# A change to a kernel

A Trainium2 kernel in raw Bass. Each change is traced through the code before it is run; then its result is given, and at the end why.

## The inputs

From the reference program:

~~~python
kernel_name = 'mk_decoder_postln_d1_seqx_r8_07e46f'
~~~

The reference program's inputs, by name, type and shape:

~~~text
x: float32 [4, 256, 256]
ctx_1024: float32 [4, 256, 128]
L0_attn_w_qkv: float32 [6144, 256]
L0_attn_w_o: float32 [256, 2048]
L0_xattn_Wq: float32 [128, 128]
L0_xattn_bq: float32 [128]
L0_xattn_Wk: float32 [128, 128]
L0_xattn_bk: float32 [128]
L0_ffn_weight: float32 [256, 256]
L0_ffn_gate_w: float32 [8, 256]
L0_ffn_A_w: float32 [8, 16, 256]
L0_ffn_B_w: float32 [8, 256, 16]
~~~

## The kernel

This version passes the check below. Parts that the changes do not touch are left out, as marked.

~~~python
from contextlib import ExitStack
import concourse.bass as bass
from concourse import mybir
F32 = mybir.dt.float32
F32R = mybir.dt.float32r
ALU = mybir.AluOpType
ACT = mybir.ActivationFunctionType
AX = mybir.AxisListType
P = 128
BATCH, SEQ, DM = 4, 256, 256
HEADS, HD, WINDOW = 16, 128, 64
CTX = 128
EXPERTS, RANK = 8, 16
LORA_ALPHA = 16.0
EPS = 1e-5
SCALE = float(HD) ** -0.5
TOK = BATCH * SEQ
KT = DM // P
TILES = TOK // P
GROUPS = HEADS // 2
SLOTS = 4
HALVES = BATCH // 2
PASS = GROUPS * 2 // SLOTS
UNITS = HALVES * PASS * SLOTS
LAST_IT = HALVES * PASS - 1
PAIR = 2 * SEQ
S0 = SEQ // 2
S1 = SEQ - WINDOW
SW = S0 + S1
FW = DM + EXPERTS + EXPERTS * RANK
PIECE = 512
QK_H0, QK_H1, WV, WO = range(4)
WARM_UP = 13
LOADED = 16
def build(nc, x_nat, x_T, ctx_T, w_qk, w_v, w_o, cross_wT, ffn_T, lora_bT,
          rope_cos, rope_sin, score_mask, identity, below, out):
    ctx = ExitStack()
    with ctx:
        def sb(name, shape, dt=F32):
            return ctx.enter_context(nc.sbuf_tensor(name, shape, dt))
        def bank(name):
            return ctx.enter_context(nc.psum_tensor(name, [P, 512], F32))
        def sem(name):
            return ctx.enter_context(nc.semaphore(name))
        x_hi = sb("x_hi", [P, KT, TOK], F32R)
        x_lo = sb("x_lo", [P, KT, TOK], F32R)
        acc = sb("acc", [P, TILES, DM])
        stage = sb("stage", [P, 4, PIECE])
        ff_sb = sb("ff_sb", [P, 2, 2, FW])
# ... lines 50 to 72 left out
        xq_w, xk_w, xbias = cross_w[:, 0:CTX], cross_w[:, CTX:2 * CTX], cross_w[:, 2 * CTX:]
        ffn_w = sb("ffn_w", [P, KT, FW])
        lora_b = sb("lora_b", [P, DM])
        tri = sb("tri", [P, EXPERTS * EXPERTS])
        nmin = sb("nmin", [P, 2, 2])
        carrier = sb("carrier", [1, 2 * SLOTS])
        rsum = sb("rsum", [P, 2, 2])
        rinv = sb("rinv", [P, 2, 2])
        xmax = sb("xmax", [P, BATCH, 2])
        xsum = sb("xsum", [P, BATCH, 2])
        xinv = sb("xinv", [P, BATCH, 2])
        stats = sb("stats", [P, TILES, 6])
        moments = sb("moments", [P, 3, TILES, 2])
        veps = sb("veps", [P, 3, TILES])
        rstd = sb("rstd", [P, 3, TILES])
        power = sb("power", [P, 2])
        nlmax = sb("nlmax", [P, TILES])
        lexp = sb("lexp", [P, TILES, EXPERTS])
        before = sb("before", [P, TILES, EXPERTS, 2, EXPERTS])
        rank = sb("rank", [P, TILES * EXPERTS])
        chosen = sb("chosen", [P, TILES, EXPERTS])
        gsum = sb("gsum", [P, TILES])
        ginv = sb("ginv", [P, TILES])
        x_first = rope[:, 0:2, :]
        x_second = energy[:, 0:2, :, :].rearrange("p a b n -> p a (b n)")
        ctx_sb = kr[:, :, :].rearrange("p a n -> p (a n)")
        flat_vals = vals[:, :, :, :, :].rearrange("p a b c n -> p (a b c n)")
        xq_sb, xk_sb = flat_vals[:, 0:TOK], flat_vals[:, TOK:2 * TOK]
        def x1_T(part):
            i, n = part
            return energy[:, i // 2 % 2, :, i % 2 * P:(i % 2 + n) * P]
        def x2_T(part):
            i, n = part
            return energy[:, 2 + i // 2 % 2, :, i % 2 * P:(i % 2 + n) * P]
        def ff(part):
            i, n = part
            return ff_sb[:, i // 2 % 2, i % 2:i % 2 + n, :]
        def lora_t(part):
            i, n = part
            return lora[:, 0, i // 2 % 2, i % 2 * P:(i % 2 + n) * P].rearrange("p (m n) -> p m n", n=P)
        def lora_tT(part):
            i, n = part
            return lora[:, 1, i // 2 % 2, i % 2 * P:(i % 2 + n) * P]
        def rows(part):
            i, n = part
            return acc[:, i:i + n, :]
        def residual_in_bank(part):
            return part[0] >= 4
        def end(part):
            return part[0] + part[1]
# ... lines 123 to 127 left out
        last_banks_T = [bank_t[0], bank_t[1], bank_t[0], bank_t[1]]
        bank_y = dict(zip(range(4, TILES), last_banks))
        bank_x1T = {0: bank_t[1], 2: bank_t[1]} | dict(zip(range(4, TILES), last_banks_T))
        bank_xm = {0: bank_q, 2: bank_q} | bank_y
        bank_x2T = {0: bank_t[0], 2: bank_k} | dict(zip(range(4, TILES), last_banks_T))
        bank_ff = {0: bank_s, 2: [bank_q, bank_k]} | {i: [bank_x2T[i]] for i in range(4, TILES)}
        bank_lT = {0: bank_t[0], 2: bank_k} | dict(zip(range(4, TILES), last_banks_T))
        bank_f = {0: bank_q, 2: bank_q} | bank_y
        ctx_in = [sem(f"ctx_in{i}") for i in range(2)]
        xT_in, tab_in, ffn_in = (sem(n) for n in ("xT_in", "tab_in", "ffn_in"))
        piece_in = [sem(f"piece_in{i}") for i in range(4)]
        hi_done = [sem(f"hi_done{i}") for i in range(4)]
        lo_done = [sem(f"lo_done{i}") for i in range(4)]
        xhi_done, x_split = sem("xhi_done"), sem("x_split")
        xT2_in = sem("xT2_in")
        zeroed = sem("zeroed")
        xproj_ready, xproj_copied = sem("xproj_ready"), sem("xproj_copied")
        energy_ready, xmax_done, xexp_done, xinv_done, energy_done = (
            sem(n) for n in ("energy_ready", "xmax_done", "xexp_done", "xinv_done", "energy_done"))
        mix_ready, mix_copied = sem("mix_ready"), sem("mix_copied")
        q_ready, k_ready, v_ready, v_copied = (sem(n) for n in ("q_ready", "k_ready", "v_ready", "v_copied"))
        q_scaled, k_scaled, q_rotated, k_rotated = (
            sem(n) for n in ("q_scaled", "k_scaled", "q_rotated", "k_rotated"))
        scores_ready, masked_done, exp_done, rinv_done, probs_done = (
            sem(n) for n in ("scores_ready", "masked_done", "exp_done", "rinv_done", "probs_done"))
        t_ready, t_copied, o_ready = sem("t_ready"), sem("t_copied"), sem("o_ready")
        head_hi_done, head_done = sem("head_hi_done"), sem("head_done")
        last_y_ready = sem("last_y_ready")
        y_ready, y_added = sem("y_ready"), sem("y_added")
        ln_moments = [sem(f"ln_moments{i}") for i in range(3)]
        ln_stats, ln_veps = sem("ln_stats"), sem("ln_veps")
        ln_rstd = [sem(f"ln_rstd{i}") for i in range(3)]
        x1_done, x1T_ready, x1T_copied = sem("x1_done"), sem("x1T_ready"), sem("x1T_copied")
        xm_ready, x2_summed, x2_done, x2T_ready, x2T_copied = (
            sem(n) for n in ("xm_ready", "x2_summed", "x2_done", "x2T_ready", "x2T_copied"))
        ff_ready, ff_copied, base_done, lmax_done, lexp_done, gate_step, lora_done = (
            sem(n) for n in ("ff_ready", "ff_copied", "base_done", "lmax_done", "lexp_done", "gate_step",
                             "lora_done"))
        lT_ready, lT_copied, f_ready, x3_summed, x3_done = (
            sem(n) for n in ("lT_ready", "lT_copied", "f_ready", "x3_summed", "x3_done"))
        out_done = sem("out_done")
        loop_half = [0]
        def back(it, slot, n):
            turns, slot = divmod(slot - n, SLOTS)
            return (it + turns if turns else it), slot
        def present(it, slot, n):
            return not isinstance(it, int) or 0 <= SLOTS * it + slot - n < UNITS
        def first(it):
            return isinstance(it, int) and it == 0
        def half_of(it):
            return it // PASS if isinstance(it, int) else loop_half[0]
        def group_of(it, slot):
            return it * 2 + (slot // 2 - GROUPS * half_of(it))
        def wait(eng, semaphore, it, slot, each, plus):
            value = it * (each * SLOTS) + (each * slot + plus)
            if not isinstance(value, int) or value > 0:
                eng.wait_ge(semaphore, value)
        def wait_piece(eng, semaphore, it, slot, each=1):
            eng.wait_ge(semaphore, it * (2 * each) + each * (slot // 2 + 1))
        def all_steps(eng, step):
            for slot in range(SLOTS):
                step(0, slot)
            loop_half[0] = 0
            with eng.Fori(1, PASS) as it:
                for slot in range(SLOTS):
                    step(it, slot)
            for slot in range(SLOTS):
                step(PASS, slot)
            loop_half[0] = 1
            with eng.Fori(PASS + 1, 2 * PASS - 1) as it:
                for slot in range(SLOTS):
                    step(it, slot)
            for slot in range(SLOTS):
                step(LAST_IT, slot)
        B0, B1 = (0, 2), (2, 2)
        T4, T5, T6, T7 = ((i, 1) for i in range(4, TILES))
        def first_of_second_half(it, slot):
            return isinstance(it, int) and it == PASS and slot == 0
        def last(it, slot, n):
            return isinstance(it, int) and it == LAST_IT and slot == n
        def staged(piece):
            if piece == WV:
                return stage[:, piece, :].rearrange("p (k n) -> p k n", k=KT)
            return stage[:, piece, :]
        def weight_part(piece, it, slot, part):
            if piece == WV:
                return (v_hi, v_lo)[part][:, :, bass.ds(group_of(it, slot) * (2 * HD), 2 * HD)]
            if piece == WO:
                return (o_hi, o_lo)[part][:, bass.ds(group_of(it, slot) * (2 * DM), 2 * DM)]
            return (qk_hi, qk_lo)[part][:, piece, :, :, :].rearrange("p a k n -> p (a k n)")
        block = ctx.enter_context(nc.Block())
        @block.sync
        def _(sp):
            def load(piece, n, g):
                src = (w_qk[g, :, 0:PIECE], w_qk[g, :, PIECE:2 * PIECE], w_v[g, :, :], w_o[g, :, :])[piece]
                if not isinstance(n, int) or n:
                    sp.wait_ge(lo_done[piece], n)
                sp.dma_start(stage[:, piece, :], src).then_inc(piece_in[piece], 16)
            sp.dma_start(ctx_sb[:, 0:PAIR], ctx_T[:, 0:PAIR]).then_inc(ctx_in[0], 16)
            sp.dma_start(cross_w[:, :], cross_wT).then_inc(ctx_in[0], 16)
            sp.dma_start(ctx_sb[:, PAIR:2 * PAIR], ctx_T[:, PAIR:2 * PAIR]).then_inc(ctx_in[1], 16)
            sp.dma_start(x_first, x_T[:, :, 0:PAIR]).then_inc(xT_in, 16)
            load(QK_H0, 0, 0)
            sp.dma_start(cosT[:, :], rope_cos).then_inc(tab_in, 16)
            sp.dma_start(sinT[:, :], rope_sin).then_inc(tab_in, 16)
            load(QK_H1, 0, 0)
            load(WV, 0, 0)
            sp.dma_start(mask[:, :], score_mask).then_inc(tab_in, 16)
            sp.dma_start(ident[:, :], identity).then_inc(tab_in, 16)
            load(WO, 0, 0)
            sp.dma_start(acc[:, :, :], x_nat).then_inc(y_added, LOADED)
            sp.dma_start(ffn_w[:, :, :], ffn_T).then_inc(ffn_in, 16)
            sp.dma_start(lora_b[:, :], lora_bT).then_inc(ffn_in, 16)
            sp.dma_start(tri[:, :], below).then_inc(ffn_in, 16)
            load(QK_H0, 1, 1)
            load(QK_H1, 1, 1)
            load(WV, 1, 1)
            sp.wait_ge(mix_ready, BATCH)
            sp.dma_start(x_second, x_T[:, :, PAIR:2 * PAIR]).then_inc(xT2_in, 16)
            load(QK_H0, 2, 2)
            load(WO, 1, 1)
            with sp.Fori(2, GROUPS - 1) as n:
                load(QK_H1, n, n)
                load(WV, n, n)
                load(QK_H0, n + 1, n + 1)
                load(WO, n, n)
            load(QK_H1, GROUPS - 1, GROUPS - 1)
            load(WV, GROUPS - 1, GROUPS - 1)
            load(QK_H0, GROUPS, 0)
            load(WO, GROUPS - 1, GROUPS - 1)
            with sp.Fori(0, GROUPS - 1) as g:
                load(QK_H1, g + GROUPS, g)
                load(QK_H0, g + (GROUPS + 1), g + 1)
            load(QK_H1, 2 * GROUPS - 1, GROUPS - 1)
            for part in (B0, B1, T4, T5, T6, T7):
                sp.wait_ge(x3_done, end(part))
                sp.dma_start(out[:, part[0]:end(part), :], rows(part)).then_inc(out_done, 16)
            sp.wait_ge(out_done, 16 * 6)
        @block.tensor
        def _(pe):
            def three_passes(dst, w, x, first, last):
                for n, (a, b) in enumerate(((0, 0), (0, 1), (1, 0))):
                    mm = pe.matmul(dst, w[a], x[b], start=first and n == 0, stop=last and n == 2)
                return mm
            def project(dst, what, it, slot):
                pair, j = half_of(it), slot % 2
                for k in range(KT):
                    mm = three_passes(dst[:, :], (qk_hi[:, j, what, k, :], qk_lo[:, j, what, k, :]),
                                      (x_hi[:, k, pair * PAIR:(pair + 1) * PAIR],
                                       x_lo[:, k, pair * PAIR:(pair + 1) * PAIR]), k == 0, k == KT - 1)
                return mm
            def q_project(it, slot):
                wait_piece(pe, lo_done[slot % 2], it, slot)
                wait(pe, q_scaled, it, slot, 1, 0)
                project(bank_q, 0, it, slot).then_inc(q_ready, 1)
            def k_project(it, slot):
                wait(pe, k_scaled, it, slot, 1, 0)
                project(bank_k, 1, it, slot).then_inc(k_ready, 1)
            def v_project(it, slot):
                if half_of(it) == 0:
                    wait_piece(pe, lo_done[WV], it, slot)
                if first(it):
                    wait(pe, v_copied, it, slot, 1, 0)
                else:
                    wait(pe, y_added, it, slot, 1, LOADED - 3)
                for m in range(2):
# ... lines 294 to 310 left out
            def transposes(it, slot):
                for b in range(2):
                    wait(pe, probs_done, it, slot, 2, b + 1)
                    wait(pe, t_copied, it, slot, 2, b - 1)
                    t, p = bank_t[b], probs[:, b, :]
                    pe.transpose(t[:, 0:P], p[:, 0:P], ident[:, :])
                    pe.transpose(t[:, P:P + WINDOW], p[0:WINDOW, P:2 * P], ident[0:WINDOW, 0:WINDOW])
                    pe.transpose(t[:, P + WINDOW:SW], p[:, 2 * P:3 * P], ident[:, :]).then_inc(t_ready, 1)
# ... lines 319 to 330 left out
            def add_residual(part, bank, stop):
                return pe.matmul(bank[:, 0:DM], ident[:, :], acc[:, part[0], :], start=False, stop=stop)
            def last_out_project(part):
                i = part[0]
                pe.wait_ge(head_done, UNITS)
                c = (i - 4) * P
                for j in range(2):
                    o = ((GROUPS - 1) * 2 + j) * DM
                    mm = three_passes(bank_y[i][:, 0:DM],
                                      (head_hi[:, 2 + j, c:c + P], head_lo[:, 2 + j, c:c + P]),
                                      [w[:, o:o + DM] for w in (o_hi, o_lo)], j == 0, False)
                pe.wait_ge(y_added, LOADED + UNITS - 5 + i // 2)
                add_residual(part, bank_y[i], True).then_inc(last_y_ready, 1)
            def out_project(it, slot):
                pair, b = divmod(slot, 2)
# ... lines 346 to 348 left out
                if present(it, slot, -3):
                    wait(pe, v_copied, *back(it, slot, -3), 1, 1)
                else:
                    wait(pe, y_added, it, slot, 1, LOADED)
                for m in range(2):
# ... lines 354 to 360 left out
            def step(it, slot):
                if last(it, slot, 2):
                    pe.wait_ge(x2_summed, end(B0))
                if first_of_second_half(it, slot):
                    pe.wait_ge(x_split, 2)
                q_project(it, slot)
                k_project(it, slot)
                if last(it, slot, 1):
                    x1_transposes(B0)
                if last(it, slot, 3):
                    x1_transposes(B1)
                    lora_transposes(B0)
                if last(it, slot, 2):
                    x2_transposes(B0)
                if first(it) and slot == 0:
                    cross_energy()
                if first(it) and slot == 1:
                    cross_transposes()
                if present(it, slot, 1):
                    v_project(*back(it, slot, 1))
                if last(it, slot, 2):
                    pe.wait_ge(masked_done, 2 * (UNITS - 3))
                    feed_forward(B0)
                if last(it, slot, 1):
                    pe.wait_ge(x1T_copied, end(B0))
                if last(it, slot, 3):
                    pe.wait_ge(x1T_copied, end(B1))
                    pe.wait_ge(lT_copied, end(B0))
                if present(it, slot, 2):
                    transposes(*back(it, slot, 2))
                if first(it) and slot == 1:
                    pe.wait_ge(mix_copied, BATCH)
                if last(it, slot, 1):
                    pe.wait_ge(q_scaled, UNITS - 2)
                    cross_mix(B0)
                if last(it, slot, 2):
                    pe.wait_ge(ff_copied, end(B0))
                if last(it, slot, 3):
                    pe.wait_ge(q_scaled, UNITS)
                    lora_add(B0)
                if present(it, slot, 1):
                    scores(*back(it, slot, 1))
                if present(it, slot, 2):
                    attend(*back(it, slot, 2))
                if present(it, slot, 4):
                    out_project(*back(it, slot, 4))
            def cross_project():
                for n in range(4):
                    pe.wait_ge(ctx_in[n // 2], (32, 16)[n // 2])
                    w, o = (xq_w, xk_w)[n % 2], (n // 2) * PAIR
                    pe.matmul(proj_bank[n][:, :], w[:, :], ctx_sb[:, o:o + PAIR],
                              start=True, stop=True).then_inc(xproj_ready, 1)
# ... lines 413 to 431 left out
            def transpose_part(part, dst):
                i, n = part
                for k in range(KT):
                    for m in range(n):
                        c = (k * n + m) * P
                        mm = pe.transpose(dst[:, c:c + P], acc[:, i + m, k * P:(k + 1) * P], ident[:, :])
                return mm
            def x1_transposes(part):
                pe.wait_ge(x1_done, end(part))
                transpose_part(part, bank_x1T[part[0]]).then_inc(x1T_ready, part[1])
            def cross_mix(part):
# ... lines 443 to 452 left out
            def x2_transposes(part):
                pe.wait_ge(x2_done, end(part))
                transpose_part(part, bank_x2T[part[0]]).then_inc(x2T_ready, part[1])
# ... lines 456 to 465 left out
            def last_gates(part):
                pe.wait_ge(x2T_copied, end(part))
                for k in range(KT):
                    mm = pe.matmul(bank_x2T[part[0]][:, DM:FW], x2_T(part)[:, k, :], ffn_w[:, k, DM:FW],
                                   start=(k == 0), stop=(k == KT - 1))
                mm.then_inc(ff_ready, 1)
            def last_dense(part):
                for k in range(KT):
                    pe.matmul(bank_f[part[0]][:, 0:DM], x2_T(part)[:, k, :], ffn_w[:, k, 0:DM],
                              start=(k == 0), stop=False)
                add_residual(part, bank_f[part[0]], False)
            def lora_transposes(part):
                i, n = part
                pe.wait_ge(lora_done, end(part))
                for m in range(n):
                    mm = pe.transpose(bank_lT[i][:, m * P:(m + 1) * P], lora_t(part)[:, m, :], ident[:, :])
                mm.then_inc(lT_ready, n)
            def lora_add(part):
                i, n = part
                pe.wait_ge(lT_copied, end(part))
                for m in range(n):
                    mm = pe.matmul(bank_f[i][:, m * DM:(m + 1) * DM], lora_tT(part)[:, m * P:(m + 1) * P],
                                   lora_b[:, :], start=not residual_in_bank(part), stop=True)
                mm.then_inc(f_ready, n)
# ... lines 490 to 497 left out
            transposes(LAST_IT, 2)
            pe.wait_ge(x3_summed, end(B0))
            cross_mix(B1)
            v_project(LAST_IT, 3)
# ... lines 502 to 529 left out
            last_gates(T5)
            pe.wait_ge(ff_copied, end(T4))
            x2_transposes(T6)
            last_dense(T5)
            pe.wait_ge(ff_copied, end(T5))
            x2_transposes(T7)
            last_gates(T6)
            last_dense(T6)
            pe.wait_ge(ff_copied, end(T6))
            lora_transposes(T4)
            last_gates(T7)
            lora_add(T4)
            last_dense(T7)
            pe.wait_ge(ff_copied, end(T7))
            lora_transposes(T5)
            lora_add(T5)
# ... lines 546 to 550 left out
        def _(dve):
            def q_scale(it, slot):
                rotate(it, slot, q_ready, q_rotated, bank_q, 0).then_inc(q_scaled, 1)
            def k_scale(it, slot):
                rotate(it, slot, k_ready, k_rotated, bank_k, 2).then_inc(k_scaled, 1)
            def rotate(it, slot, ready, rotated, src, n):
                wait(dve, ready, it, slot, 1, 1)
                wait(dve, rotated, it, slot, 1, 0)
                h = HD // 2
                dve.tensor_tensor(rope[:, n, :], src[:, :], cosT[:, :], ALU.mult)
                dve.tensor_tensor(rope[0:h, n + 1, :], src[h:HD, :], sinT[h:HD, :], ALU.mult)
                return dve.tensor_tensor(rope[h:HD, n + 1, :], src[0:h, :], sinT[0:h, :], ALU.mult)
            def mask_and_max(it, slot):
                for b in range(2):
# ... lines 565 to 571 left out
            def normalise(it, slot):
                for b in range(2):
                    wait(dve, exp_done, it, slot, 2, b + 1)
                    dve.reciprocal(rinv[:, b, :], rsum[:, b, :]).then_inc(rinv_done, 1)
                    wait(dve, rinv_done, it, slot, 2, b + 1)
                    dve.tensor_scalar(probs[:, b, 0:S0], probs[:, b, 0:S0], rinv[:, b, 0:1], None, ALU.mult)
                    dve.tensor_scalar(probs[:, b, P + WINDOW:], probs[:, b, P + WINDOW:], rinv[:, b, 1:2],
                                      None, ALU.mult).then_inc(probs_done, 1)
            def head_low(it, slot):
                wait(dve, head_hi_done, it, slot, 1, 1)
                dve.tensor_tensor(head_lo[:, slot, :], bank_o[:, :], head_hi[:, slot, :].bitcast(F32),
                                  ALU.subtract).then_inc(head_done, 1)
            def add_output(it, slot):
                wait(dve, y_ready, it, slot, 1, 1)
                wait(dve, y_added, it, slot, 1, LOADED)
                sums = rows((4 * half_of(it) + 2 * (slot % 2), 2)).rearrange("p m n -> p (m n)")
                dve.tensor_tensor(sums, bank_vy[:, :], sums, ALU.add).then_inc(y_added, 1)
            def cross_max(b):
                dve.wait_ge(energy_ready, b + 1)
                dve.tensor_reduce(xmax[:, b, :], proj_bank[b][:, :].rearrange("p (m n) -> p m n", m=2),
                                  AX.X, ALU.max, negate=True).then_inc(xmax_done, 1)
            def cross_normalise(b):
# ... lines 594 to 596 left out
                for m in range(2):
                    last = dve.tensor_scalar(energy[:, b, m, :], energy[:, b, m, :], xinv[:, b, m:m + 1],
                                             None, ALU.mult)
                last.then_inc(energy_done, 1)
            def split_x_first():
                dve.wait_ge(xT_in, 16)
                dve.tensor_copy(x_hi[:, :, 0:PAIR], x_first).then_inc(xhi_done, 1)
                dve.wait_ge(xhi_done, 1)
                dve.tensor_tensor(x_lo[:, :, 0:PAIR], x_first, x_hi[:, :, 0:PAIR].bitcast(F32),
                                  ALU.subtract).then_inc(x_split, 1)
            def step(it, slot):
                q_scale(it, slot)
                k_scale(it, slot)
                if first(it) and slot == 0:
                    for b in range(BATCH):
                        cross_max(b)
                    for b in range(BATCH):
                        cross_normalise(b)
                if present(it, slot, 1):
                    mask_and_max(*back(it, slot, 1))
                if last(it, slot, 0):
                    norm_sums(0, B0)
                    norm_sums(0, B1)
                if last(it, slot, 1):
                    ln2_sums(B0)
                if last(it, slot, 2):
                    gating(B0)
                if last(it, slot, 3):
                    ln3_sums(B0)
                if present(it, slot, 1):
                    normalise(*back(it, slot, 1))
                if last(it, slot, 0):
                    norm_apply(0, B0, x1_done)
                if last(it, slot, 1):
                    norm_apply(1, B0, x2_done)
                if present(it, slot, 4):
                    add_output(*back(it, slot, 4))
                if present(it, slot, 2):
                    head_low(*back(it, slot, 2))
                if last(it, slot, 1):
                    norm_apply(0, B1, x1_done)
                if last(it, slot, 3):
                    norm_apply(2, B0, x3_done)
            counted = 0
            def summed(part, m):
                return bank_y[m][:, 0:DM] if residual_in_bank(part) else acc[:, m, :]
            def norm_sums(norm, part):
                nonlocal counted
                i, n = part
                for m in range(i, i + n):
# ... lines 647 to 649 left out
                for m in range(i, i + n):
                    last = dve.bn_aggr(moments[:, norm, m, :], stats[:, m, :])
                last.then_inc(ln_moments[norm], n)
            def norm_apply(norm, part, done):
                dve.wait_ge(ln_rstd[norm], end(part))
                for m in range(part[0], end(part)):
                    dve.tensor_scalar(acc[:, m, :], summed(part, m), moments[:, norm, m, 0:1],
                                      rstd[:, norm, m:m + 1], ALU.subtract, ALU.mult).then_inc(done, 1)
            def last_sums(norm, part, ready, value):
                dve.wait_ge(ready, value)
                norm_sums(norm, part)
            def ln2_sums(part):
                i, n = part
                dve.wait_ge(x1_done, end(part))
                dve.wait_ge(xm_ready, end(part))
                dve.tensor_tensor(rows(part), bank_xm[i][:, 0:n * DM].rearrange("p (m n) -> p m n", m=n),
# ... lines 666 to 668 left out
            gates = 0
            def counted_gate(instruction):
                nonlocal gates
                gates += 1
                instruction.then_inc(gate_step, 1)
                return gates
            def gating(part):
                (i, n), e8, z = part, EXPERTS, end(part)
                f = ff(part)
                logit = f[:, :, DM:DM + e8]
                dve.wait_ge(ff_copied, z)
                dve.tensor_reduce(nlmax[:, i:z], logit, AX.X, ALU.max, negate=True).then_inc(lmax_done, n)
                for t in range(i, z):
                    other = logit[:, t - i, :].unsqueeze(1).to_broadcast([P, e8, e8])
                    mine = logit[:, t - i, :].unsqueeze(2).to_broadcast([P, e8, e8])
                    larger, equal = before[:, t, :, 0, :], before[:, t, :, 1, :]
                    compared = counted_gate(dve.tensor_tensor(equal, other, mine, ALU.is_equal))
                    dve.tensor_tensor(larger, other, mine, ALU.is_gt)
                    dve.wait_ge(gate_step, compared)
                    made = counted_gate(dve.tensor_tensor(
                        equal, equal, tri[:, :].rearrange("p (e f) -> p e f", f=e8), ALU.mult))
                dve.wait_ge(gate_step, made)
                made = counted_gate(dve.tensor_reduce(
                    rank[:, i * e8:z * e8], before[:, i:z, :, :, :].rearrange("p m e t f -> p (m e) (t f)"),
                    AX.X, ALU.add))
                dve.wait_ge(lexp_done, z)
                dve.wait_ge(gate_step, made)
                for t in range(i, z):
                    made = counted_gate(dve.scalar_tensor_tensor(
                        chosen[:, t, :], rank[:, t * e8:(t + 1) * e8], 1.5, lexp[:, t, :], ALU.is_lt, ALU.mult,
                        accum_out=gsum[:, t:t + 1]))
                dve.wait_ge(gate_step, made)
                made = counted_gate(dve.reciprocal(ginv[:, i:z], gsum[:, i:z]))
                dve.wait_ge(gate_step, made)
                for t in range(i, z):
                    dve.scalar_tensor_tensor(lora_t(part)[:, t - i, :].rearrange("p (e r) -> p e r", e=e8),
                                             f[:, t - i, DM + e8:FW].rearrange("p (e r) -> p e r", e=e8),
                                             ginv[:, t:t + 1],
                                             chosen[:, t, :].unsqueeze(2).to_broadcast([P, e8, RANK]),
                                             ALU.mult, ALU.mult).then_inc(lora_done, 1)
            def ln3_sums(part):
                i, n = part
                dve.wait_ge(base_done, end(part))
                dve.wait_ge(f_ready, end(part))
                dve.tensor_tensor(rows(part), bank_f[i][:, 0:n * DM].rearrange("p (m n) -> p m n", m=n),
                                  rows(part), ALU.add).then_inc(x3_summed, n)
                dve.wait_ge(x3_summed, end(part))
                norm_sums(2, part)
            for b in range(2):
                dve.memset(probs[:, b, P:P + WINDOW], 0.0).then_inc(zeroed, 1)
            dve.memset(power[:, :], -0.5).then_inc(zeroed, 1)
            split_x_first()
            dve.wait_ge(x_split, 1)
            dve.wait_ge(tab_in, 64)
            all_steps(dve, step)
            mask_and_max(LAST_IT, 3)
            normalise(LAST_IT, 3)
            ln2_sums(B1)
            head_low(LAST_IT, 2)
            norm_apply(1, B1, x2_done)
            add_output(LAST_IT, 0)
            head_low(LAST_IT, 3)
            add_output(LAST_IT, 1)
            last_sums(0, T4, last_y_ready, 1)
            last_sums(0, T5, last_y_ready, 2)
            norm_apply(0, T4, x1_done)
            last_sums(0, T6, last_y_ready, 3)
            norm_apply(0, T5, x1_done)
            last_sums(0, T7, last_y_ready, 4)
            norm_apply(0, T6, x1_done)
            norm_apply(0, T7, x1_done)
            last_sums(1, T4, xm_ready, end(T4))
            gating(B1)
            norm_apply(1, T4, x2_done)
            last_sums(1, T5, xm_ready, end(T5))
            last_sums(1, T6, xm_ready, end(T6))
            norm_apply(1, T5, x2_done)
            last_sums(1, T7, xm_ready, end(T7))
            norm_apply(1, T6, x2_done)
            norm_apply(1, T7, x2_done)
            gating(T4)
            ln3_sums(B1)
            gating(T5)
            norm_apply(2, B1, x3_done)
            last_sums(2, T4, f_ready, end(T4))
            gating(T6)
            norm_apply(2, T4, x3_done)
            last_sums(2, T5, f_ready, end(T5))
            gating(T7)
            norm_apply(2, T5, x3_done)
            last_sums(2, T6, f_ready, end(T6))
            last_sums(2, T7, f_ready, end(T7))
            norm_apply(2, T6, x3_done)
            norm_apply(2, T7, x3_done)
        @block.scalar
        def _(act):
            def weight_high(piece, it, slot):
                wait_piece(act, piece_in[piece], it, slot, 16)
                if piece in (QK_H0, QK_H1):
                    wait(act, k_ready, it, slot, 1, -1)
                act.activation(weight_part(piece, it, slot, 0), staged(piece), ACT.Copy).then_inc(hi_done[piece], 1)
            def copy_probs(it, slot):
                for b in range(2):
                    wait(act, t_ready, it, slot, 2, b + 1)
                    wait(act, o_ready, it, slot, 2, b - 1)
                    act.activation(probs_T[:, b, :], bank_t[b][:, 0:SW], ACT.Copy).then_inc(t_copied, 1)
            def head_high(it, slot):
                wait(act, o_ready, it, slot, 2, 2)
                if not first(it):
                    wait(act, y_added, it, 2 * (slot // 2), 1, LOADED - 2)
                act.activation(head_hi[:, slot, :], bank_o[:, :], ACT.Copy).then_inc(head_hi_done, 1)
            def exps(it, slot):
                for b in range(2):
                    wait(act, masked_done, it, slot, 2, b + 1)
                    wait(act, t_ready, it, slot, 2, b - 1)
                    act.activation(probs[:, b, 0:S0], masked[:, b, 0:S0], ACT.Exp, bias=nmin[:, b, 0:1],
                                   scale=-1.0, accum_out=rsum[:, b, 0:1])
                    act.activation(probs[:, b, P + WINDOW:], masked[:, b, S0:SW], ACT.Exp, bias=nmin[:, b, 1:2],
                                   scale=-1.0, accum_out=rsum[:, b, 1:2]).then_inc(exp_done, 1)
            def copy_values(it, slot):
                pair, b = divmod(slot, 2)
                wait(act, v_ready, it, slot, 1, 1)
                wait(act, o_ready, it, 2 * pair, 2, -4)
                act.activation(vals[:, pair, b, :, :].rearrange("p m n -> p (m n)"), bank_vy[:, :],
                               ACT.Copy).then_inc(v_copied, 1)
            def step(it, slot):
                if present(it, slot, -1):
                    ahead = back(it, slot, -1)
                    weight_high(ahead[1] % 2, *ahead)
                if half_of(it) == 0:
                    weight_high((WV, WO)[slot % 2], it, slot)
                if last(it, slot, 1):
                    copy_x1T(B0)
                if last(it, slot, 3):
                    copy_x1T(B1)
                    copy_loraT(B0)
                if last(it, slot, 2):
                    copy_x2T(B0)
                if first(it) and slot == 2:
                    act.wait_ge(xT2_in, 16)
                    act.activation(x_hi[:, :, PAIR:2 * PAIR], x_second, ACT.Copy).then_inc(xhi_done, 1)
                if first(it) and slot == 0:
                    cross_exps()
                if first(it) and slot == 1:
                    copy_mix()
                if present(it, slot, 1):
                    copy_values(*back(it, slot, 1))
                if last(it, slot, 2):
                    copy_ff(B0)
                if present(it, slot, 2):
                    copy_probs(*back(it, slot, 2))
                if present(it, slot, 1):
                    exps(*back(it, slot, 1))
                if last(it, slot, 2):
                    gate_exps(B0)
                if present(it, slot, 2):
                    head_high(*back(it, slot, 2))
            def cross_exps():
                for b in range(BATCH):
                    act.wait_ge(xmax_done, b + 1)
                    for m in range(2):
                        last = act.activation(energy[:, b, m, :], proj_bank[b][:, m * SEQ:(m + 1) * SEQ], ACT.Exp,
                                              bias=xmax[:, b, m:m + 1], accum_out=xsum[:, b, m:m + 1])
                    last.then_inc(xexp_done, 1)
            def copy_mix():
                for b in range(BATCH):
                    act.wait_ge(mix_ready, b + 1)
                    act.activation(mix_T[:, b, :, :].rearrange("p k n -> p (k n)"), proj_bank[b][:, :],
                                   ACT.Copy).then_inc(mix_copied, 1)
            def add_bias(n):
                act.wait_ge(xproj_ready, n + 1)
                act.wait_ge(ctx_in[0], 32)
                dst, o = (xq_sb, xk_sb)[n % 2], (n // 2) * PAIR
                act.activation(dst[:, o:o + PAIR], proj_bank[n][:, :], ACT.Identity,
                               bias=xbias[:, n % 2:n % 2 + 1]).then_inc(xproj_copied, 1)
            def copy_T(src, dst, part, copied):
                n = part[1] * P
                act.activation(dst, src[:, 0:KT * n].rearrange("p (k n) -> p k n", k=KT),
                               ACT.Copy).then_inc(copied, part[1])
            def copy_x1T(part):
                act.wait_ge(x1T_ready, end(part))
                copy_T(bank_x1T[part[0]], x1_T(part), part, x1T_copied)
            def copy_x2T(part):
                act.wait_ge(x2T_ready, end(part))
                copy_T(bank_x2T[part[0]], x2_T(part), part, x2T_copied)
            def copy_ff(part):
                o = DM if residual_in_bank(part) else 0
                for m in range(part[1]):
                    act.wait_ge(ff_ready, part[0] + m + 1)
                    act.activation(ff(part)[:, m, o:FW], bank_ff[part[0]][m][:, o:FW],
                                   ACT.Copy).then_inc(ff_copied, 1)
            def gate_exps(part):
                act.wait_ge(lmax_done, end(part))
                for m in range(part[1]):
                    i = part[0] + m
                    act.activation(lexp[:, i, :], ff(part)[:, m, DM:DM + EXPERTS], ACT.Exp,
                                   bias=nlmax[:, i:i + 1]).then_inc(lexp_done, 1)
            def copy_loraT(part):
                act.wait_ge(lT_ready, end(part))
                act.activation(lora_tT(part), bank_lT[part[0]][:, 0:part[1] * P],
                               ACT.Copy, scale=LORA_ALPHA).then_inc(lT_copied, part[1])
            add_bias(0)
            weight_high(QK_H0, 0, 0)
            for n in (1, 2, 3):
                add_bias(n)
            act.wait_ge(zeroed, 3)
            all_steps(act, step)
            copy_probs(LAST_IT, 2)
            exps(LAST_IT, 3)
            copy_values(LAST_IT, 3)
            head_high(LAST_IT, 2)
            copy_probs(LAST_IT, 3)
            head_high(LAST_IT, 3)
            copy_x2T(B1)
            copy_x1T(T4)
            copy_x1T(T5)
            copy_ff(B1)
            copy_x1T(T6)
            copy_x1T(T7)
            gate_exps(B1)
            copy_loraT(B1)
            copy_x2T(T4)
            copy_x2T(T5)
            copy_ff(T4)
            copy_ff(T5)
            copy_x2T(T6)
            gate_exps(T4)
            copy_x2T(T7)
            copy_ff(T6)
            copy_loraT(T4)
            gate_exps(T5)
            copy_ff(T7)
            copy_loraT(T5)
            gate_exps(T6)
            copy_loraT(T6)
            gate_exps(T7)
            copy_loraT(T7)
        @block.gpsimd
        def _(pool):
            def weight_low(piece, it, slot):
                wait_piece(pool, hi_done[piece], it, slot)
                pool.tensor_tensor(weight_part(piece, it, slot, 1), staged(piece),
                                   weight_part(piece, it, slot, 0).bitcast(F32),
                                   ALU.subtract).then_inc(lo_done[piece], 1)
            def rotate(it, slot, scaled, n, dst, rotated):
                wait(pool, scaled, it, slot, 1, 1)
                wait(pool, scores_ready, it, slot, 2, -2)
                pool.tensor_tensor(dst[:, slot % 2, :], rope[:, n, :], rope[:, n + 1, :],
                                   ALU.add).then_inc(rotated, 1)
            def step(it, slot):
                if present(it, slot, -1):
                    ahead = back(it, slot, -1)
                    weight_low(ahead[1] % 2, *ahead)
                if half_of(it) == 0:
                    weight_low((WV, WO)[slot % 2], it, slot)
                rotate(it, slot, q_scaled, 0, qr, q_rotated)
                rotate(it, slot, k_scaled, 2, kr, k_rotated)
                if first(it) and slot == 2:
                    pool.wait_ge(xhi_done, 2)
                    pool.tensor_tensor(x_lo[:, :, PAIR:2 * PAIR], x_second,
                                       x_hi[:, :, PAIR:2 * PAIR].bitcast(F32), ALU.subtract).then_inc(x_split, 1)
                if last(it, slot, 0):
                    inverse_std(0, B0)
                    inverse_std(0, B1)
                if last(it, slot, 1):
                    inverse_std(1, B0)
                if last(it, slot, 2):
                    add_dense(B0)
                if last(it, slot, 3):
                    inverse_std(2, B0)
            count = 0
            def inverse_std(norm, part):
                nonlocal count
                i, z = part[0], end(part)
                pool.wait_ge(ln_moments[norm], z)
                pool.tensor_scalar(veps[:, norm, i:z], moments[:, norm, i:z, 1], EPS, None,
                                   ALU.add).then_inc(ln_veps, 1)
                count += 1
                pool.wait_ge(ln_veps, count)
                pool.tensor_tensor(rstd[:, norm, i:z], veps[:, norm, i:z], power[:, 0:z - i],
                                   ALU.pow).then_inc(ln_rstd[norm], z - i)
            def add_dense(part):
                pool.wait_ge(ff_copied, end(part))
                pool.tensor_tensor(rows(part), rows(part), ff(part)[:, :, 0:DM],
                                   ALU.add).then_inc(base_done, part[1])
            pool.wait_ge(zeroed, 3)
            weight_low(QK_H0, 0, 0)
            all_steps(pool, step)
            inverse_std(1, B1)
            for part in (T4, T5, T6, T7):
                inverse_std(0, part)
            inverse_std(1, T4)
            add_dense(B1)
            for part in (T5, T6, T7):
                inverse_std(1, part)
            inverse_std(2, B1)
            for part in (T4, T5, T6, T7):
                inverse_std(2, part)
def kernel(**inputs):
    import numpy as np
    import concourse.bacc as bacc
    from concourse.bass_utils import run_bass_kernel_spmd
    f32 = np.float32
    a = {k: np.asarray(v) for k, v in inputs.items()}
    x = a["x"].reshape(TOK, DM)
    wqkv, inner = a["L0_attn_w_qkv"], HEADS * HD
    qk = wqkv[:2 * inner].reshape(2, GROUPS, 2, HD, KT, P)
    v = wqkv[2 * inner:].reshape(GROUPS, 2 * HD, KT, P)
    o = a["L0_attn_w_o"].reshape(DM, GROUPS, 2, HD)
    lay = {
        "x_nat": x.reshape(TILES, P, DM).transpose(1, 0, 2),
        "x_T": x.reshape(TOK, KT, P).transpose(2, 1, 0),
        "ctx_T": a["ctx_1024"].reshape(TOK, CTX).T,
        "w_qk": qk.transpose(1, 5, 2, 0, 4, 3).reshape(GROUPS, P, 2 * PIECE),
        "w_v": v.transpose(0, 3, 2, 1).reshape(GROUPS, P, PIECE),
        "w_o": o.transpose(1, 3, 2, 0).reshape(GROUPS, P, PIECE),
        "cross_wT": np.concatenate([a["L0_xattn_Wq"].T, a["L0_xattn_Wk"].T,
                                    np.stack([a["L0_xattn_bq"], a["L0_xattn_bk"]], axis=1)], axis=1),
        "ffn_T": np.concatenate([a["L0_ffn_weight"], a["L0_ffn_gate_w"],
                                 a["L0_ffn_A_w"].reshape(EXPERTS * RANK, DM)], axis=0)
                   .reshape(FW, KT, P).transpose(2, 1, 0),
        "lora_bT": a["L0_ffn_B_w"].transpose(0, 2, 1).reshape(EXPERTS * RANK, DM),
    }
    half = HD // 2
    inv_freq = (f32(1.0) / f32(10000.0) ** (np.arange(0, HD, 2, dtype=f32) / f32(HD))).astype(f32)
    angle = inv_freq[:, None] * np.arange(SEQ, dtype=f32)[None, :]
    cos, sin = np.cos(angle).astype(f32), np.sin(angle).astype(f32)
    query = np.arange(P)[:, None]
    key0, key1 = np.arange(S0)[None, :], np.arange(WINDOW, SEQ)[None, :]
    seen = np.concatenate([(key0 <= query) & (key0 > query - WINDOW),
                           (key1 <= query + P) & (key1 > query + P - WINDOW)], axis=1)
    expert = np.arange(EXPERTS)
    lay |= {
        "rope_cos": np.tile(np.concatenate([cos, cos]), (1, 2)),
        "rope_sin": np.tile(np.concatenate([sin, -sin]), (1, 2)),
        "score_mask": np.where(seen, f32(0), f32(-1e30)),
        "identity": np.eye(P, dtype=f32),
        "below": np.tile((expert[None, :] < expert[:, None]).astype(f32).reshape(1, -1), (P, 1)),
    }
    nc = bacc.Bacc("TRN2", target_bir_lowering=False, num_devices=1)
    arrays, args = {}, []
    for name, value in lay.items():
        arrays[name + "_dram"] = np.ascontiguousarray(value)
        args.append(nc.dram_tensor(name + "_dram", value.shape, F32, kind="ExternalInput").ap())
    args.append(nc.dram_tensor("out_dram", (P, TILES, DM), F32, kind="ExternalOutput").ap())
    build(nc, *args)
    r = run_bass_kernel_spmd(nc, [arrays], core_ids=[0])
    got = r.results[0]["out_dram"]
    return np.ascontiguousarray(got.transpose(1, 0, 2)).reshape(BATCH, SEQ, DM)
~~~

## The check

Each version is built for the chip and then run in the instruction-level simulator with its race detector on. The run must end, and the outputs must be finite and agree with the reference within bounds. A version can fail by a data race, a semaphore race, a deadlock, NaN or inf, wrong values, a read of memory that it has not written, or a refusal by the build. The simulator fills memory that was never written with NaN and refuses most reads of bytes that still belong to an earlier tile.

## Change 1, to the kernel above

~~~diff
--- before.py
+++ after.py
@@ -30,7 +30,7 @@
 FW = DM + EXPERTS + EXPERTS * RANK
 PIECE = 512
 QK_H0, QK_H1, WV, WO = range(4)
-WARM_UP = 13
+WARM_UP = 15
 LOADED = 16
 def build(nc, x_nat, x_T, ctx_T, w_qk, w_v, w_o, cross_wT, ffn_T, lora_bT,
           rope_cos, rope_sin, score_mask, identity, below, out):
@@ -85,6 +85,7 @@
         moments = sb("moments", [P, 3, TILES, 2])
         veps = sb("veps", [P, 3, TILES])
         rstd = sb("rstd", [P, 3, TILES])
+        nshift = sb("nshift", [P, 3, TILES])
         power = sb("power", [P, 2])
         nlmax = sb("nlmax", [P, TILES])
         lexp = sb("lexp", [P, TILES, EXPERTS])
@@ -160,6 +161,7 @@
         x1_done, x1T_ready, x1T_copied = sem("x1_done"), sem("x1T_ready"), sem("x1T_copied")
         xm_ready, x2_summed, x2_done, x2T_ready, x2T_copied = (
             sem(n) for n in ("xm_ready", "x2_summed", "x2_done", "x2T_ready", "x2T_copied"))
+        tie_step, ties_done, shift_done = sem("tie_step"), sem("ties_done"), sem("shift_done")
         ff_ready, ff_copied, base_done, lmax_done, lexp_done, gate_step, lora_done = (
             sem(n) for n in ("ff_ready", "ff_copied", "base_done", "lmax_done", "lexp_done", "gate_step",
                              "lora_done"))
@@ -681,12 +683,8 @@
                 for t in range(i, z):
                     other = logit[:, t - i, :].unsqueeze(1).to_broadcast([P, e8, e8])
                     mine = logit[:, t - i, :].unsqueeze(2).to_broadcast([P, e8, e8])
-                    larger, equal = before[:, t, :, 0, :], before[:, t, :, 1, :]
-                    compared = counted_gate(dve.tensor_tensor(equal, other, mine, ALU.is_equal))
-                    dve.tensor_tensor(larger, other, mine, ALU.is_gt)
-                    dve.wait_ge(gate_step, compared)
-                    made = counted_gate(dve.tensor_tensor(
-                        equal, equal, tri[:, :].rearrange("p (e f) -> p e f", f=e8), ALU.mult))
+                    made = counted_gate(dve.tensor_tensor(before[:, t, :, 0, :], other, mine, ALU.is_gt))
+                dve.wait_ge(ties_done, z)
                 dve.wait_ge(gate_step, made)
                 made = counted_gate(dve.tensor_reduce(
                     rank[:, i * e8:z * e8], before[:, i:z, :, :, :].rearrange("p m e t f -> p (m e) (t f)"),
@@ -731,12 +729,8 @@
             add_output(LAST_IT, 1)
             last_sums(0, T4, last_y_ready, 1)
             last_sums(0, T5, last_y_ready, 2)
-            norm_apply(0, T4, x1_done)
             last_sums(0, T6, last_y_ready, 3)
-            norm_apply(0, T5, x1_done)
             last_sums(0, T7, last_y_ready, 4)
-            norm_apply(0, T6, x1_done)
-            norm_apply(0, T7, x1_done)
             last_sums(1, T4, xm_ready, end(T4))
             gating(B1)
             norm_apply(1, T4, x2_done)
@@ -749,16 +743,12 @@
             gating(T4)
             ln3_sums(B1)
             gating(T5)
-            norm_apply(2, B1, x3_done)
             last_sums(2, T4, f_ready, end(T4))
             gating(T6)
-            norm_apply(2, T4, x3_done)
             last_sums(2, T5, f_ready, end(T5))
             gating(T7)
-            norm_apply(2, T5, x3_done)
             last_sums(2, T6, f_ready, end(T6))
             last_sums(2, T7, f_ready, end(T7))
-            norm_apply(2, T6, x3_done)
             norm_apply(2, T7, x3_done)
         @block.scalar
         def _(act):
@@ -841,6 +831,15 @@
                 dst, o = (xq_sb, xk_sb)[n % 2], (n // 2) * PAIR
                 act.activation(dst[:, o:o + PAIR], proj_bank[n][:, :], ACT.Identity,
                                bias=xbias[:, n % 2:n % 2 + 1]).then_inc(xproj_copied, 1)
+            shifts = 0
+            def norm_apply(norm, part, done):
+                nonlocal shifts
+                shifts += part[1]
+                act.wait_ge(shift_done, shifts)
+                for m in range(part[0], end(part)):
+                    src = bank_y[m][:, 0:DM] if residual_in_bank(part) else acc[:, m, :]
+                    act.activation(acc[:, m, :], src, ACT.Identity, bias=nshift[:, norm, m:m + 1],
+                                   scale=rstd[:, norm, m:m + 1]).then_inc(done, 1)
             def copy_T(src, dst, part, copied):
                 n = part[1] * P
                 act.activation(dst, src[:, 0:KT * n].rearrange("p (k n) -> p k n", k=KT),
@@ -880,12 +879,16 @@
             copy_probs(LAST_IT, 3)
             head_high(LAST_IT, 3)
             copy_x2T(B1)
+            norm_apply(0, T4, x1_done)
             copy_x1T(T4)
+            norm_apply(0, T5, x1_done)
             copy_x1T(T5)
             copy_ff(B1)
+            norm_apply(0, T6, x1_done)
             copy_x1T(T6)
+            gate_exps(B1)
+            norm_apply(0, T7, x1_done)
             copy_x1T(T7)
-            gate_exps(B1)
             copy_loraT(B1)
             copy_x2T(T4)
             copy_x2T(T5)
@@ -900,9 +903,13 @@
             copy_ff(T7)
             copy_loraT(T5)
             gate_exps(T6)
+            norm_apply(2, B1, x3_done)
             copy_loraT(T6)
             gate_exps(T7)
+            norm_apply(2, T4, x3_done)
             copy_loraT(T7)
+            norm_apply(2, T5, x3_done)
+            norm_apply(2, T6, x3_done)
         @block.gpsimd
         def _(pool):
             def weight_low(piece, it, slot):
@@ -933,6 +940,7 @@
                 if last(it, slot, 1):
                     inverse_std(1, B0)
                 if last(it, slot, 2):
+                    ties(B0)
                     add_dense(B0)
                 if last(it, slot, 3):
                     inverse_std(2, B0)
@@ -947,6 +955,25 @@
                 pool.wait_ge(ln_veps, count)
                 pool.tensor_tensor(rstd[:, norm, i:z], veps[:, norm, i:z], power[:, 0:z - i],
                                    ALU.pow).then_inc(ln_rstd[norm], z - i)
+            steps_of_ties = 0
+            def ties(part):
+                nonlocal steps_of_ties
+                pool.wait_ge(ff_copied, end(part))
+                for m in range(part[1]):
+                    logit = ff(part)[:, m, DM:DM + EXPERTS]
+                    equal = before[:, part[0] + m, :, 1, :]
+                    pool.tensor_tensor(equal, logit.unsqueeze(1).to_broadcast([P, EXPERTS, EXPERTS]),
+                                       logit.unsqueeze(2).to_broadcast([P, EXPERTS, EXPERTS]),
+                                       ALU.is_equal).then_inc(tie_step, 1)
+                    steps_of_ties += 1
+                    pool.wait_ge(tie_step, steps_of_ties)
+                    pool.tensor_tensor(equal, equal, tri[:, :].rearrange("p (e f) -> p e f", f=EXPERTS),
+                                       ALU.mult).then_inc(ties_done, 1)
+            def shift(norm, part):
+                pool.wait_ge(ln_rstd[norm], end(part))
+                for m in range(part[0], end(part)):
+                    pool.tensor_scalar(nshift[:, norm, m:m + 1], moments[:, norm, m, 0:1], rstd[:, norm, m:m + 1],
+                                       -1.0, ALU.mult, ALU.mult).then_inc(shift_done, 1)
             def add_dense(part):
                 pool.wait_ge(ff_copied, end(part))
                 pool.tensor_tensor(rows(part), rows(part), ff(part)[:, :, 0:DM],
@@ -955,15 +982,31 @@
             weight_low(QK_H0, 0, 0)
             all_steps(pool, step)
             inverse_std(1, B1)
+            inverse_std(0, T4)
+            shift(0, T4)
+            inverse_std(0, T5)
+            shift(0, T5)
+            inverse_std(0, T6)
+            shift(0, T6)
+            ties(B1)
+            inverse_std(0, T7)
+            shift(0, T7)
+            add_dense(B1)
             for part in (T4, T5, T6, T7):
-                inverse_std(0, part)
-            inverse_std(1, T4)
-            add_dense(B1)
-            for part in (T5, T6, T7):
                 inverse_std(1, part)
+            ties(T4)
             inverse_std(2, B1)
-            for part in (T4, T5, T6, T7):
-                inverse_std(2, part)
+            shift(2, B1)
+            ties(T5)
+            ties(T6)
+            inverse_std(2, T4)
+            shift(2, T4)
+            ties(T7)
+            inverse_std(2, T5)
+            shift(2, T5)
+            inverse_std(2, T6)
+            shift(2, T6)
+            inverse_std(2, T7)
 def kernel(**inputs):
     import numpy as np
     import concourse.bacc as bacc
~~~

### Trace

1. The diff, in order.
 - `WARM_UP` goes from 13 to 15; its use is left out.
 - New SBUF `nshift` is [P,3,TILES], 96 bytes per partition.
 - New semaphores are `tie_step`, `ties_done` and `shift_done`.
 - `gating` on Vector keeps only `is_gt` and waits `ties_done, z`; the equality half of `before` moves to Pool.
 - Vector's tail drops `norm_apply(0, T4..T7)` and `norm_apply(2, B1/T4/T5/T6)`, and keeps `norm_apply(2, T7, x3_done)`.
 - ACT gains its own `norm_apply`, called for those eight parts, and `gate_exps(B1)` moves ahead of `copy_x1T(T7)`.
 - Pool gains `ties` and `shift`, and its tail is reordered.

2. Arithmetic and operands of the new normalisation. Pool writes `nshift = moments[...,0] * rstd * -1.0`. ACT computes Identity(rstd*x + nshift) = (x - mean)*rstd, the old value. Pool touches only SBUF here: `moments`, `rstd`, `nshift`, `ff_sb`, `before`, `tri`. ACT reads `bank_y[m][:, 0:DM]`, and PSUM reads by ScalarE are legal. `nshift` is [P,1] per call and is written before each ACT read if the counts agree.

3. Do the `shift_done` counts name the same tile on both sides? Pool order is (0,T4)=1, (0,T5)=2, (0,T6)=3, (0,T7)=4, (2,B1)=6, (2,T4)=7, (2,T5)=8, (2,T6)=9. ACT's `shifts` runs through 1, 2, 3, 4, 6, 7, 8, 9 in the same order of parts. They match, all from one engine.

4. Is `rstd` visible to `shift` and to ACT? `shift` has `pool.wait_ge(ln_rstd[norm], end(part))`, so Pool waits for its own pow. The subsequent `shift_done` increment carries that order to ACT. `moments` came from Vector through `ln_moments[norm]`, waited in `inverse_std`. For T4 to T7, Vector had waited `last_y_ready` or `f_ready` before the statistics, so the matmul into `bank_y` precedes ACT's read through the same chain.

5. Ties. `ties_done` is 2 after B0, 4 after B1, then 5, 6, 7, 8; `gating` waits z = 2, 4, 5, 6, 7, 8. Pool's order B0, B1, T4, T5, T6, T7 agrees. The multiply that rereads `equal` is guarded by `pool.wait_ge(tie_step, steps_of_ties)`. On Vector, `made` now counts the last `is_gt`; that wait covers the reduce's other input. `tri` arrives on `ffn_in`; the wait for it lies in omitted matmul code, upstream of `ff_copied`, and is not judged.

6. Can `ff` be overwritten under `ties`? `copy_ff(T6)` rewrites B1's first slot. Before it ACT runs `copy_loraT(B1)`, which needs `lT_ready` 4, hence `lora_done` 4, hence `gating(B1)`, which waited `ties_done` 4. For T4 over B0, `gating(B0)` had waited `ties_done` 2, and its LoRA chain finishes earlier. Closed.

7. Cyclic waits in the tail.
 - In its tail Vector issues all four `last_sums(0, ...)` before its own next wait on Pool's ties, in `gating(B1)`.
 - Pool's `ties(B1)` needs `ff_copied` 4; ACT's `copy_ff(B1)` follows only T4 and T5 normalisations, whose shifts Pool issued earlier.
 - `gate_exps(B1)` needs `lmax_done` 4, after Vector's `last_sums(1, T4, xm_ready, 5)`. That needs `cross_mix(T4)`. Whether the tensor queue transposes T7 first is in omitted lines, so it cannot be decided here.
 - `ties(T4)` follows `inverse_std(1,T7)`, whose sums precede `gating(T4)` on Vector.
 - `ties(T5)` follows `shift(2,B1)`, and `ln3_sums(B1)` precedes `gating(T5)`. `ties(T6)` stands before `inverse_std(2,T4)`. `ties(T7)` follows `inverse_std(2, T4)`, whose sums precede `gating(T7)` on Vector.
 - ACT's `norm_apply(2,B1)` before `copy_loraT(T6)` waits for shift 6, and `norm_apply(2,T4)` before `copy_loraT(T7)` for shift 7; neither depends on those copies.
 No printed cycle appears.

8. `x1_done` now has two incrementing engines. Vector supplies 1 to 4 for B0 and B1; ACT supplies 5 to 8. ACT's first comes after `shift_done` 1, after Pool's wait for T4's moments. Is Vector's count 4 complete by then? ACT's earlier `copy_x1T(B1)` waited `x1T_ready` 4, and the transposes behind that waited `x1_done` 4. Ordered.

9. `x3_done` has two as well. Vector gives 2 for B0, ACT gives 3 to 4 (B1), then T4, T5, T6, and Vector gives T7. Sync reads it as a prefix count: `sp.wait_ge(x3_done, end(part))` with 2, 4, 5, 6, 7, 8, each followed by a store of `rows(part)`. What holds Vector's T7 increment behind ACT's T5 and T6? `norm_apply(2, T7, ...)` on Vector waits `ln_rstd[2]` 8, set by Pool's `inverse_std(2, T7)`. Pool issues that after `shift(2, T6)`, but Pool never waits for ACT's `norm_apply(2, T5)` or `norm_apply(2, T6)`. Vector's own `last_sums(2, T7, f_ready, 8)` depends on `copy_loraT(T7)`, which is after ACT's `norm_apply(2, T4)` but before T5 and T6 on ACT.

10. So T4 is ordered before T7, while T5 and T6 are not. With `x3_done` at 5, Vector's T7 may raise it to 6 before ACT's T5, or with T5 counted may raise it to 7 before T6. Then `wait_ge(x3_done, 7)` passes and Sync stores `acc[:, 6, :]` while ACT may still be writing it. The engines run independently and synchronise only through semaphores, as the Trainium skill's architecture overview states, so no issue order across queues helps. The waits for 6 and 7 can each be met by different increments. In the old tail all these increments came from Vector in one order.

11. Weighing. The definite fault is the shared `x3_done` prefix count, an ambiguity present in the wait graph whatever the actual timing. The consequent unordered DMA read of `acc` rows for T5 or T6 is the same fault seen as a data race, and depends on the semaphore ambiguity. The `gate_exps(B1)` hang risk rests on unseen lines. The forecast is that the race detector rejects the `x3_done` wait as a semaphore race.

Verdict before the run: it fails with a semaphore race (chance of passing: 5 in 100).

### Result

The version was refused by the build.

~~~text
AssertionError: tensor_tensor on nc.gpsimd: is_equal with in0 dt.float32, in1 dt.float32 and out dt.float32 has no Pool-engine datapath: with a floating-point out the Pool engine runs only pow, or add, subtract and mult on floating-point inputs (neuron-cc: NCC_IBIR766 "the Pool engine only supports pow/add/subtract/mult for float TensorTensor", or NCC_IXCG966 / NCC_IXCG083 when in0 is a 32- or 64-bit integer); use nc.vector.tensor_tensor
  line 983, in _: all_steps(pool, step)
  line 203, in all_steps: step(LAST_IT, slot)
  line 943, in step: ties(B0)
  line 965, in ties: pool.tensor_tensor(equal, logit.unsqueeze(1).to_broadcast([P, EXPERTS, EXPERTS]),
~~~

## Trying a fix

The build refuses `pool.tensor_tensor(..., ALU.is_equal)` in `ties`, reached first by `ties(B0)` in the step at `LAST_IT`. Inputs and output are float32, for which this Pool instruction has only pow, add, subtract and mult. The change moved that comparison from Vector to Pool; it is the only such call printed. A repair can put the comparison on an engine whose `tensor_tensor` has it. Vector already forms `other` and `mine` for `is_gt`, so it can write the equality half and raise `tie_step`; Pool keeps the legal multiply by `tri` and `ties_done`. Steps 9 and 10 also name a fault hidden behind the refusal: Vector's T7 increment of `x3_done` is unordered with ACT's T5 and T6 ones. Vector must wait for 7 before it.

~~~diff
--- before.py
+++ after.py
@@ -684,4 +684,5 @@
                     other = logit[:, t - i, :].unsqueeze(1).to_broadcast([P, e8, e8])
                     mine = logit[:, t - i, :].unsqueeze(2).to_broadcast([P, e8, e8])
+                    dve.tensor_tensor(before[:, t, :, 1, :], other, mine, ALU.is_equal).then_inc(tie_step, 1)
                     made = counted_gate(dve.tensor_tensor(before[:, t, :, 0, :], other, mine, ALU.is_gt))
                 dve.wait_ge(ties_done, z)
@@ -750,4 +751,5 @@
             last_sums(2, T6, f_ready, end(T6))
             last_sums(2, T7, f_ready, end(T7))
+            dve.wait_ge(x3_done, end(T6))
             norm_apply(2, T7, x3_done)
         @block.scalar
@@ -961,9 +963,5 @@
                 pool.wait_ge(ff_copied, end(part))
                 for m in range(part[1]):
-                    logit = ff(part)[:, m, DM:DM + EXPERTS]
                     equal = before[:, part[0] + m, :, 1, :]
-                    pool.tensor_tensor(equal, logit.unsqueeze(1).to_broadcast([P, EXPERTS, EXPERTS]),
-                                       logit.unsqueeze(2).to_broadcast([P, EXPERTS, EXPERTS]),
-                                       ALU.is_equal).then_inc(tie_step, 1)
                     steps_of_ties += 1
                     pool.wait_ge(tie_step, steps_of_ties)
~~~

Vector raises `tie_step` once per tile in the part order in which Pool counts, so each multiply follows its comparison and the reduce still follows `ties_done`. The wait for `x3_done` 7 needs only ACT's T5 and T6 results, whose shifts do not need T7's output. The new risk is that Pool's `ties` now waits on Vector's `gating`; the printed tails show no cycle. What remains is the tensor queue's left-out order around `cross_mix(T4)` and T7, so a pass is likelier than not. Chance of passing: 72 in 100.

The patched version passed the check.

The run confirms that `is_equal` on Vector with the `tri` multiply on Pool passes. It does not prove the `x3_done` hunk, which no run tested alone, and the patched version was not run on a chip. The patch cures the fault. It gives up the comparison on Pool and the overlap of Vector's T7 write with ACT's T5 and T6; a separate count for T7 that Sync also waits on would keep that overlap. "needs only ACT's T5 and T6 results" is false: 7 also counts B0, B1 and T4.

## Why change 1 failed

The rule comes from the message: the opcode and the dtypes of a Pool `tensor_tensor` are judged together, and the builder stops at the first form that Pool lacks. No semaphore value or timing enters into it. Before the change every comparison stood on Vector, and Pool's calls used only subtract, add and pow.

On a chip. The build refuses this version, so no program exists and nothing reaches a chip.

The trace in hindsight. Step 5 followed the `ties` counts and the `tie_step` guard but never asked whether Pool can run `ALU.is_equal` on float32. Step 2 had tested Pool's operands only for memory ("Pool touches only SBUF here"), which covers PSUM access and not the opcode. The printed passing kernel gave a hint, though no proof: its comparisons all sit on Vector.

Step 11 therefore ranked a run-time fault first, although a build refusal precedes any run, and its forecast that the race detector would reject this version was wrong. The ambiguity of steps 9 and 10 follows from the printed lines, but no run showed it, since the patched version orders Vector's T7 increment as well. The shift and tie counts of steps 3 and 5 recount correctly. The hang that step 7 left open did not appear when the patched version ran.

To carry over. When a `tensor_tensor` moves from Vector to Pool, check its ALU op together with its input and output dtypes against what Pool supports, before tracing any semaphore. A float32 `is_equal` is refused there, while pow, add, subtract and mult are allowed.
